# A change to a kernel

A Trainium2 kernel in raw Bass. Each change is traced through the code before it is run; then its result is given, and at the end why.

## The inputs

The reference program's inputs, by name, type and shape:

~~~text
L0_attn_x: float32 [4, 1024, 512]
L0_attn_qkv_w: float32 [1536, 512]
L0_attn_qkv_norm_w: float32 [512]
L0_attn_proj_w: float32 [512, 512]
L0_attn_proj_norm_w: float32 [512]
L0_attn_norm_w: float32 [512]
L0_attn_s: float32 [16]
L0_ffn_w_gate: float32 [2048, 512]
L0_ffn_w_up: float32 [2048, 512]
L0_ffn_w_down: float32 [512, 2048]
~~~

## The kernel

This version passes the check below. Parts that the changes do not touch are left out, as marked.

~~~python
import numpy as np
import concourse.bass as bass
from concourse import mybir
F32, F16, U32, I32 = mybir.dt.float32, mybir.dt.float16, mybir.dt.uint32, mybir.dt.int32
ALU = mybir.AluOpType
ACT = mybir.ActivationFunctionType
AX = mybir.AxisListType
P = 128
D = 512
KT = D // P
HEADS, HD = 16, 32
HPG = P // HD
GROUPS = HEADS // HPG
BATCH, SEQ = 4, 1024
TOK = BATCH * SEQ
BLK = 512
TPB = BLK // P
BPB = SEQ // BLK
NBLK = TOK // BLK
HALF = 2 * P
HID = 2048
HT = HID // P
NQ = 4
HPQ = HT // NQ
STEPS = 2 * GROUPS
LN_EPS, RMS_EPS, OUT_EPS = 1e-5, float(np.finfo(np.float32).eps), 1e-6
MAGIC = 1.5 * 2.0 ** 23
LEAST = 1e-12
X_SCALE = 2.0 ** 10
H_SCALE = 2.0 ** 9
QKV_SCALE = 2.0 ** -4
SCORE_SCALE = 2.0 ** -20
QL_SCALE = 2.0 ** -24
OUT_UNIT = 2.0 ** 32
class Count:
    def __init__(self, nc, name, per, before=0):
        self.sem, self.per, self.before = nc.alloc_semaphore(name), per, before
    def at(self, blk, k):
        if isinstance(blk, int):
            return self.before + self.per * blk + k
        return blk * self.per + (self.before + k)
def schedule():
    tiles = [[(kind, h) for h in range(HPQ * q, HPQ * (q + 1)) for kind in ("G", "U")] for q in range(NQ)]
    down = [[("D", q, c) for c in range(TPB)] for q in range(NQ)]
    def mix(q):
        return [x for n in range(TPB) for x in (*tiles[q][2 * n:2 * n + 2], down[q - 1][n])]
    fill = iter(tiles[0] + mix(1) + mix(2) + tiles[3] + down[2] + down[3])
    def f(n=1):
        return [next(fill) for _ in range(n)]
    seq = [("V", 0), ("V", 1), ("Q", 0), ("K", 0)]
    for s in range(STEPS):
        after = s == GROUPS
# ... lines 53 to 64 left out
    seq += f() + [("PJ", 3)] + f() + [("TH", 2), ("TH", 3)] + f()
    assert not list(fill)
    return seq
SEQUENCE = schedule()
FIRST_TILES = [("ST", 0), ("TX", 0), ("TX", 1), ("TH", 0), ("TH", 1),
               ("ST", 1), ("TX", 2), ("TX", 3), ("TH", 2), ("TH", 3)]
Y_ADDS = [it for it in SEQUENCE if it[0] in ("D", "PJ")]
POOLED = [it for it in SEQUENCE if it[0] in ("V", "Q", "K", "KT", "KV", "ZT", "PJ", "TX", "TH", "D")]
N_SHARED = 4
assert len(POOLED) % N_SHARED == 0
def build(nc, x, qkv_t, proj_t, gate_t, up_t, down_t, qn_w, on_w, pn_w, s_row, s_part, out):
    def sb(name, shape, dt):
        return nc.alloc_sbuf_tensor(name, shape, dt)
    wg = [sb(f"wg_{n}", [P, KT, HID], F16) for n in ("hi", "lo")]
    wu = [sb(f"wu_{n}", [P, KT, HID], F16) for n in ("hi", "lo")]
    wd = [sb(f"wd_{n}", [P, HT, D], F16) for n in ("hi", "lo")]
    wq = sb("wq", [P, KT, 3 * D], F16)
    wp = sb("wp", [P, KT, D], F16)
    arena = sb("arena", [P, 8192], F32)
    gated = [[arena[:, 2048 * b + 1024 * n:2048 * b + 1024 * (n + 1)].bitcast(F16)
              .rearrange("p (t n) -> p t n", t=HPQ) for n in range(2)] for b in range(2)]
    y = arena[:, 4096:6144].rearrange("p (c n) -> p c n", c=TPB)
# ... lines 87 to 92 left out
    xin = sb("xin", [P, 2, D], F32)
# ... lines 94 to 100 left out
    state = sb("state", [P, 2, GROUPS, P], F32)
# ... lines 102 to 106 left out
    mask = sb("mask", [P, HEADS, P], F32)
    lam_q = sb("lam_q", [P, GROUPS, P], F32)
    lam_k = sb("lam_k", [P, GROUPS, P], F32)
    diag = sb("diag", [P, P], F32)
    qn_b = sb("qn_b", [P, D], F32)
    on2_b = sb("on2_b", [P, D], F32)
    op_b = sb("op_b", [P, D], F32)
    ident = sb("ident", [P, P], F32)
    sr = sb("sr", [P, HEADS], F32)
    sp = sb("sp", [P, GROUPS], F32)
    head = sb("head", [P, 5, HEADS], F32)
    part = sb("part", [P, 6, GROUPS], F32)
    pm = sb("pm", [P, 16], F32)
    am = sb("am", [P, 16], F32)
    p2 = sb("p2", [P, 16], F32)
    ip = sb("ip", [P, 16], F32)
    ws = sb("ws", [P, 16], F32)
    sgate = sb("sgate", [P, NQ], F32)
    cu = sb("cu", [P, NQ], F32)
    cd = sb("cd", [P, NQ], F32)
    beta = sb("beta", [P, 16], F32)
    st6 = sb("st6", [P, 2, 6], F32)
    idle = sb("idle", [P, 1], F32)
    mv = sb("mv", [P, 2, 2], F32)
    var_ab = sb("var_ab", [P, 3, 2], F32)
    rs = sb("rs", [P, 2, 2], F32)
    mhalf = sb("mhalf", [P, 4], F32)
    nrm = sb("nrm", [P, 5, 2], F32)
    banks = [nc.alloc_psum_tensor(f"bank{n}", [P, 512], F32) for n in range(8)]
    b_gate, b_up, b_sc, b_o = banks[0], banks[1], banks[2], banks[3]
    shared = banks[4:8]
    def bank_of(it):
        return shared[POOLED.index(it) % N_SHARED]
    C = lambda name, per, before=0: Count(nc, name, per, before)
# ... lines 141 to 146 left out
    ve = {k: C("dve_" + k, n, b) for k, n, b in (
        ("V", 4, 0), ("Q", 8, 1), ("K", 8, 1), ("KT", 8, 1), ("KVM", 8, 1), ("S1", 8, 0), ("S2", 8, 0),
        ("SM", 16, 1), ("SL", 16, 0), ("OUT", 8, 1), ("SUM", 4, 1), ("U", 2, 0), ("ZN", 4, 0), ("Z", 4, 1),
        ("Y", 20, 21), ("XN", 4, 4), ("H", 4, 4), ("TX", 4, 4), ("TH", 4, 4), ("VAR", 2, 2),
        ("GT", 16, 1), ("GL", 16, 1), ("CHAIN", 12, 12))}
    po = {k: C("pool_" + k, n, b) for k, n, b in (("RS", 2, 2), ("R", 2, 0))}
    ld_x = [C(f"ld_x{n}", 32, 32) for n in range(2)]
    ld_y, st_y = C("ld_y", 16), C("st_y", 64, 16)
    def sem(name):
        return nc.alloc_semaphore(name)
    ld_tab, ld_proj, ld_rows = sem("ld_tab"), sem("ld_proj"), sem("ld_rows")
    ld_qkv = [sem(f"ld_qkv{n}") for n in range(KT)]
    ld_piece = [sem(f"ld_piece{n}") for n in range(3)]
    s_ident, s_iota, s_set, s_exp, s_mask, s_tab = (sem(n) for n in (
        "ident", "iota", "set", "exp", "masked", "tables"))
    s_pro, s_sum, s_tern, s_red, s_all, s_scale, s_whi, s_wlo, s_ones, s_ffn = (sem(n) for n in (
        "pro_chain", "beta_sum", "ternary", "piece_max", "piece_allmax", "piece_scale", "piece_hi",
        "piece_lo", "beta_total", "ffn_ready"))
    pieces = [(kind, q) for q in range(NQ) for kind in ("gate", "up", "down")]
    dram = {"gate": gate_t, "up": up_t, "down": down_t}
    def slot(n):
        return arena[:, 2048 * (n % 3):2048 * (n % 3 + 1)].rearrange("p (k n) -> p k n", k=4)
    def piece_parts(n):
        kind, q = pieces[n]
        if kind == "down":
            return [w[:, HPQ * q:HPQ * (q + 1), :] for w in wd]
        return [w[:, :, 512 * q:512 * (q + 1)] for w in (wg if kind == "gate" else wu)]
    def shared_free(it, blk, executed):
        order = [i for i in POOLED if i in executed]
        n, at = order.index(it), bank_of(it)
        for back in range(1, len(order) + 1):
            other = order[n - back]
            if bank_of(other) is at:
                wrapped = n - back < 0
                break
        if wrapped and isinstance(blk, int):
            return None
        cnt, k = {"D": lambda: (ve["Y"], Y_ADDS.index(other) + 1), "PJ": lambda: (ve["Y"], Y_ADDS.index(other) + 1),
                  "ZT": lambda: (ve["Z"], other[1] + 1), "KV": lambda: (ve["KVM"], other[1] + 1),
                  }.get(other[0], lambda: (ve[other[0]], other[1] + 1))()
        return cnt.sem, cnt.at(blk, k - (cnt.per if wrapped else 0))
    def tensor_item(e, it, blk, executed):
        kind = it[0]
        if kind in ("NA", "NR", "ST"):
            return
        if kind in ("V", "Q", "K", "KT", "KV", "ZT", "PJ", "TX", "TH", "D"):
            free = shared_free(it, blk, executed)
            if free:
                e.wait_ge(*free)
            bank = bank_of(it)
        def products(dst, lhs, rhs, start=True, stop=True):
            for n, (a, b) in enumerate(zip(lhs, rhs)):
                last = e.matmul(dst, a, b, start=start and n == 0, stop=stop and n == len(lhs) - 1)
            return last
# ... lines 201 to 206 left out
        elif kind in ("Q", "K"):
# ... lines 208 to 219 left out
            last.then_inc(pe["KT"].sem, 1)
# ... lines 221 to 230 left out
            e.wait_ge(ve["KT"].sem, ve["KT"].at(blk, s + 1))
# ... lines 232 to 265 left out
        elif kind in ("TX", "TH"):
# ... lines 267 to 272 left out
        elif kind in ("G", "U"):
            h = it[1]
            if (kind, h) == ("G", 0):
                e.wait_ge(ve["TX"].sem, ve["TX"].at(blk, 0))
                e.wait_ge(s_ffn, NQ)
            t = slice(P * h, P * (h + 1))
            w, bank, free = (wg, b_gate, ac["SILU"]) if kind == "G" else (wu, b_up, ve["GT"])
            e.wait_ge(free.sem, free.at(blk, h))
            products(bank[:, :], [w[n][:, k, t] for k in range(KT) for n in (0, 0, 1)],
                     [xt[n][:, k, :] for k in range(KT) for n in (0, 1, 0)]).then_inc(pe[kind].sem, 1)
        elif kind == "D":
            _, q, c = it
            e.wait_ge(ve["GL"].sem, ve["GL"].at(blk, HPQ * (q + 1)))
            g, t = gated[q % 2], slice(P * c, P * (c + 1))
            products(bank[:, :], [g[n][:, i, t] for i in range(HPQ) for n in (0, 0, 1)],
                     [wd[n][:, HPQ * q + i, :] for i in range(HPQ) for n in (0, 1, 0)]).then_inc(pe["D"].sem, 1)
    def scalar_item(e, it, blk):
        kind = it[0]
# ... lines 291 to 304 left out
            e.wait_ge(pe["KT"].sem, pe["KT"].at(blk, it[1] + 1))
            e.activation(kt[0][:, :], bank_of(it)[:, 0:HALF], ACT.Copy).then_inc(ac["KT"].sem, 1)
# ... lines 307 to 321 left out
        elif kind in ("TX", "TH"):
# ... lines 323 to 330 left out
            e.wait_ge(pe["G"].sem, pe["G"].at(blk, h + 1))
            e.wait_ge(ve["GL"].sem, ve["GL"].at(blk, h))
# ... lines 333 to 336 left out
            e.wait_ge(ve["GT"].sem, ve["GT"].at(blk, h + 1))
            e.activation(gated[q % 2][0][:, h % HPQ, :], sg[:, :], ACT.Copy).then_inc(ac["GH"].sem, 1)
    chain = [0]
    def vector_item(e, it, blk):
        kind = it[0]
        def lo(dst, src, scale, hi, ready, k):
            e.wait_ge(ready.sem, ready.at(blk, k))
            if scale == 1.0:
                return e.tensor_tensor(dst, src, hi, ALU.subtract)
            return e.scalar_tensor_tensor(out=dst, in0=src, scalar=scale, in1=hi, op0=ALU.mult, op1=ALU.subtract)
        def link(ins):
            chain[0] += 1
            ins.then_inc(ve["CHAIN"].sem, 1)
            e.wait_ge(ve["CHAIN"].sem, ve["CHAIN"].at(blk, chain[0]))
# ... lines 351 to 374 left out
            lo(kt[1][:, :], bank_of(it)[:, 0:HALF], 1.0, kt[0][:, :], ac["KT"], s + 1).then_inc(ve["KT"].sem, 1)
# ... lines 376 to 394 left out
                                   in1=kvm[:, 1, :], op0=ALU.mult, op1=ALU.add).then_inc(ve["S2"].sem, 1)
# ... lines 396 to 417 left out
                                   op0=ALU.mult, op1=ALU.add).then_inc(ve["U"].sem, 1)
# ... lines 419 to 426 left out
        elif kind in ("PJ", "D"):
# ... lines 428 to 467 left out
            e.wait_ge(pe["U"].sem, pe["U"].at(blk, h + 1))
            e.wait_ge(ac["SILU"].sem, ac["SILU"].at(blk, h + 1))
            e.scalar_tensor_tensor(out=sg[:, :], in0=b_up[:, :], scalar=cu[:, q:q + 1], in1=sg[:, :],
                                   op0=ALU.mult, op1=ALU.mult).then_inc(ve["GT"].sem, 1)
            lo(gated[q % 2][1][:, h % HPQ, :], sg[:, :], 1.0, gated[q % 2][0][:, h % HPQ, :], ac["GH"], h + 1)\
                .then_inc(ve["GL"].sem, 1)
    def pool_item(e, it, blk):
        if it[0] == "ST":
            e.wait_ge(ve["VAR"].sem, ve["VAR"].at(blk, it[1] + 1))
            e.tensor_tensor(rs[:, :, :], var_ab[:, 0:2, :], mhalf[:, :].rearrange("p (a b) -> p a b", a=2), ALU.pow)\
                .then_inc(po["RS"].sem, 1)
        elif it[0] == "NR":
            e.wait_ge(ve["U"].sem, ve["U"].at(blk, it[1] + 1))
            e.tensor_tensor(nrm[:, 4, :], nrm[:, 3, :], mhalf[:, 0:2], ALU.pow).then_inc(po["R"].sem, 1)
    def load_x(e, blk, row, c):
        if not (isinstance(blk, int) and c < 2):
            e.wait_ge(pe["TH"].sem, pe["TH"].at(blk, c - 1))
        src = x[bass.ds(row + P * c, P), :] if not isinstance(row, int) else x[row + P * c:row + P * (c + 1), :]
        e.dma_start(xin[:, c % 2, :], src).then_inc(ld_x[c % 2].sem, 16)
    def blocks(e, body, batch=None):
        with e.Fori(0, BATCH) as b:
            if batch:
                batch()
            with e.Fori(0, BPB) as hb:
                body(b * BPB + hb)
    with nc.Block() as block:
        @block.sync
        def _(e):
            e.sem_inc(st_y.sem, st_y.before)
            for c in range(2):
                load_x(e, -1, 0, c)
            for c in range(KT):
                e.dma_start(arena[:, 1536 * c:1536 * (c + 1)], qkv_t[:, 1536 * c:1536 * (c + 1)]).then_inc(ld_qkv[c], 16)
            e.dma_start(arena[:, 6144:8192], proj_t).then_inc(ld_proj, 16)
            for c in range(2, TPB):
                load_x(e, -1, 0, c)
            for n, (kind, q) in enumerate(pieces):
                if n < 3:
                    e.wait_ge(s_tern, KT)
                else:
                    e.wait_ge(s_wlo, n - 2)
                e.dma_start(slot(n), dram[kind][q, :, :, :]).then_inc(ld_piece[n % 3], 16)
            e.wait_ge(s_wlo, len(pieces))
            def body(blk):
                e.wait_ge(st_y.sem, st_y.at(blk, 0))
                e.dma_start(y[:, :, :], x[bass.ds(blk * BLK, BLK), :].rearrange("(c p) n -> p c n", p=P))\
                    .then_inc(ld_y.sem, 16)
                ahead = (blk + 1) % NBLK * BLK
                for c in range(TPB):
                    load_x(e, blk, ahead, c)
                for c in range(TPB):
                    k = max(n for n, it in enumerate(Y_ADDS) if it[-1] == c) + 1
                    e.wait_ge(ve["Y"].sem, ve["Y"].at(blk, k))
                    e.dma_start(out[bass.ds(blk * BLK + P * c, P), :], y[:, c, :]).then_inc(st_y.sem, 16)
            blocks(e, body)
            e.wait_ge(st_y.sem, st_y.at(NBLK, 0))
        @block.gpsimd
        def _(e):
            e.memset(ident[:, :], 0.0).then_inc(s_ident, 1)
            e.wait_ge(s_ident, 1)
            e.affine_select(out=ident[:, :], in_=ident[:, :], compare_op=ALU.not_equal, fill=1.0, base=0,
                            pattern=[[-1, P]], channel_multiplier=1).then_inc(s_ident, 1)
            e.memset(mhalf[:, :], -0.5).then_inc(s_ident, 1)
            e.iota(sm[:, 0, :].bitcast(I32), [[1, P]], base=0, channel_multiplier=-1).then_inc(s_iota, 1)
            e.iota(sm[:, 1, :].bitcast(I32), [[1, P]], base=0, channel_multiplier=0).then_inc(s_iota, 1)
            e.wait_ge(s_ident, 3)
            for it in FIRST_TILES[:5]:
                pool_item(e, it, -1)
            e.wait_ge(s_exp, 1)
            e.affine_select(out=mask[:, :, :], in_=mask[:, :, :], compare_op=ALU.is_ge, fill=0.0, base=0,
                            pattern=[[0, HEADS], [1, P]], channel_multiplier=-1).then_inc(s_mask, 1)
            for it in FIRST_TILES[5:]:
                pool_item(e, it, -1)
            for n in range(len(pieces)):
                e.wait_ge(s_red, n + 1)
                e.partition_all_reduce(am[:, n:n + 1], pm[:, n:n + 1], P, bass.bass_isa.ReduceOp.max).then_inc(s_all, 1)
            def body(blk):
                for it in SEQUENCE:
                    pool_item(e, it, blk)
            blocks(e, body)
        @block.scalar
        def _(e):
            e.sem_inc(ac["SILU"].sem, ac["SILU"].before)
            for dst, src in ((sr[:, :], s_row.partition_broadcast(P)), (sp[:, :], s_part)):
                e.dma_start(dst, src).then_inc(ld_tab, 16)
            for dst, src in ((qn_b[:, :], qn_w), (on2_b[:, :], on_w), (op_b[:, :], pn_w)):
                e.dma_start(dst, src.partition_broadcast(P)).then_inc(ld_rows, 16)
            e.wait_ge(s_set, 2)
            for h in range(HEADS):
                last = e.activation(mask[:, h, :], ramp_diff, ACT.Exp, scale=head[:, 0, h:h + 1],
                                    bias=head[:, 1, h:h + 1])
            last.then_inc(s_exp, 1)
            for j in range(GROUPS):
                e.activation(lam_q[:, j, :], ramp, ACT.Exp, scale=part[:, 0, j:j + 1], bias=part[:, 1, j:j + 1])
                e.activation(lam_k[:, j, :], ramp_back, ACT.Exp, scale=part[:, 0, j:j + 1], bias=part[:, 2, j:j + 1])
            e.activation(head[:, 2, :], head[:, 1, :], ACT.Exp, scale=-1.0)
            e.activation(part[:, 4, :], part[:, 0, :], ACT.Exp, scale=float(P))
            e.activation(part[:, 5, :], part[:, 2, :], ACT.Exp, scale=-1.0).then_inc(s_exp, 1)
            for it in FIRST_TILES:
                scalar_item(e, it, -1)
            for n in range(len(pieces)):
                e.wait_ge(s_scale, n + 1)
                e.activation(piece_parts(n)[0], slot(n), ACT.Copy, scale=ws[:, n:n + 1]).then_inc(s_whi, 1)
            def body(blk):
                for it in SEQUENCE:
                    scalar_item(e, it, blk)
            blocks(e, body)
        @block.tensor
        def _(e):
            e.sem_inc(pe["ZT"].sem, pe["ZT"].before)
            e.wait_ge(s_ident, 2)
            for it in FIRST_TILES[:5]:
                tensor_item(e, it, -1, FIRST_TILES)
            for n in range(2):
                e.wait_ge(s_sum, n + 1)
                e.matmul(b_gate[:, n:n + 1] if n == 0 else b_up[:, 0:1], state[:, 0, 0, :], beta[:, n:n + 1],
                         start=True, stop=True).then_inc(s_ones, 1)
            for it in FIRST_TILES[5:]:
                tensor_item(e, it, -1, FIRST_TILES)
            e.wait_ge(s_tab, 1)
            def body(blk):
                for it in SEQUENCE:
                    tensor_item(e, it, blk, SEQUENCE)
            blocks(e, body)
        @block.vector
        def _(e):
            done = [0]
            def link(ins):
                done[0] += 1
                ins.then_inc(s_pro, 1)
                e.wait_ge(s_pro, done[0])
# ... lines 599 to 604 left out
                e.memset(diag[r, r], 1.0)
            for name in ("Q", "K", "KT", "KVM", "SM", "OUT", "SUM", "Z", "Y", "GT", "GL"):
                e.sem_inc(ve[name].sem, ve[name].before)
            e.wait_ge(ld_tab, 32)
            e.tensor_scalar(head[:, 0, :], sr[:, :], -1.0, None, ALU.mult)
            e.tensor_scalar(part[:, 0, :], sp[:, :], -1.0, None, ALU.mult)
            e.tensor_scalar(head[:, 1, :], sr[:, :], 0.0, float(P - 1), ALU.min, ALU.mult)
# ... lines 612 to 614 left out
            e.tensor_scalar(ramp_diff, sm[:, 0, :].bitcast(I32), 0.0, None, ALU.max)
            e.tensor_scalar(ramp_back, sm[:, 1, :].bitcast(I32), -1.0, float(P), ALU.mult, ALU.add)
            e.tensor_copy(ramp, sm[:, 1, :].bitcast(I32)).then_inc(s_set, 1)
            e.wait_ge(ld_rows, 48)
            e.tensor_reduce(am[:, 12:13], qn_b[:, :], axis=AX.X, op=ALU.max, apply_absolute_value=True)
            link(e.tensor_reduce(am[:, 13:14], op_b[:, :], axis=AX.X, op=ALU.max, apply_absolute_value=True))
            def power(a, b):
                link(e.tensor_scalar(am[:, a:b], am[:, a:b], LEAST, None, ALU.max))
                link(e.tensor_scalar(p2[:, a:b].bitcast(U32), am[:, a:b].bitcast(U32), 0x7F800000, None, ALU.bitwise_and))
                link(e.reciprocal(ip[:, a:b], p2[:, a:b]))
            power(12, 14)
            link(e.tensor_scalar(qn_b[:, :], qn_b[:, :], ip[:, 12:13], H_SCALE, ALU.mult, ALU.mult))
            for it in FIRST_TILES[:5]:
                vector_item(e, it, -1)
            link(e.tensor_tensor(op_b[:, :], op_b[:, :], on2_b[:, :], ALU.mult))
            e.tensor_scalar(op_b[:, :], op_b[:, :], ip[:, 13:14], H_SCALE, ALU.mult, ALU.mult)
            e.tensor_tensor(on2_b[:, :], on2_b[:, :], on2_b[:, :], ALU.mult)
            for c in range(KT):
                e.wait_ge(ld_qkv[c], 16)
                last = e.tensor_reduce(beta[:, 12 + c:13 + c], arena[:, 1536 * c:1536 * (c + 1)], axis=AX.X,
                                       op=ALU.add, apply_absolute_value=True)
            link(last)
            e.tensor_reduce(beta[:, 0:1], beta[:, 12:16], axis=AX.X, op=ALU.add).then_inc(s_sum, 1)
            e.wait_ge(ld_proj, 16)
            e.tensor_reduce(beta[:, 1:2], arena[:, 6144:8192], axis=AX.X, op=ALU.add,
                            apply_absolute_value=True).then_inc(s_sum, 1)
            e.wait_ge(s_ones, 2)
            link(e.tensor_scalar(beta[:, 2:3], b_gate[:, 0:1], 1.0 / (3 * D * D), 1e-5, ALU.mult, ALU.max))
            link(e.tensor_scalar(beta[:, 3:4], b_up[:, 0:1], 1.0 / (D * D), 1e-5, ALU.mult, ALU.max))
            link(e.reciprocal(beta[:, 4:6], beta[:, 2:4]))
            for a in range(KT + 1):
                lo_, hi_ = (1536 * a, 1536 * (a + 1)) if a < KT else (6144, 8192)
                w, sc = arena[:, lo_:hi_], beta[:, 4:5] if a < KT else beta[:, 5:6]
                dst = wq[:, a, :] if a < KT else wp[:, :, :].rearrange("p k n -> p (k n)")
                link(e.tensor_scalar(w, w, sc, MAGIC, ALU.mult, ALU.add))
                link(e.tensor_scalar(w, w, -MAGIC, 1.0, ALU.add, ALU.min))
                e.tensor_scalar(dst, w, -1.0, None, ALU.max).then_inc(s_tern, 1)
            link(e.tensor_scalar(beta[:, 6:7], beta[:, 2:3], p2[:, 12:13], 1.0 / H_SCALE, ALU.mult, ALU.mult))
            e.tensor_scalar(beta[:, 8:9], beta[:, 3:4], p2[:, 13:14], 1.0 / H_SCALE, ALU.mult, ALU.mult)
            link(e.tensor_scalar(beta[:, 7:8], beta[:, 6:7], beta[:, 6:7], OUT_UNIT * HD ** -0.5, ALU.mult, ALU.mult))
            e.wait_ge(s_exp, 2)
            link(e.tensor_scalar(head[:, 3, :], head[:, 2, :], beta[:, 6:7], beta[:, 7:8], ALU.mult, ALU.mult))
            e.tensor_scalar(lam_q[:, :, :], lam_q[:, :, :], QL_SCALE, None, ALU.mult)
            e.tensor_scalar(lam_k[:, :, :], lam_k[:, :, :], QKV_SCALE, None, ALU.mult)
            e.wait_ge(s_mask, 1)
            e.tensor_scalar(mask[:, :, :], mask[:, :, :], SCORE_SCALE, None, ALU.mult).then_inc(s_tab, 1)
            for it in FIRST_TILES[5:]:
                vector_item(e, it, -1)
            for n in range(len(pieces) + 1):
                if n < len(pieces):
                    e.wait_ge(ld_piece[n % 3], 16 * (n // 3 + 1))
                    e.tensor_reduce(pm[:, n:n + 1], slot(n), axis=AX.XY, op=ALU.max,
                                    apply_absolute_value=True).then_inc(s_red, 1)
                if n:
                    m = n - 1
                    e.wait_ge(s_all, m + 1)
                    power(m, m + 1)
                    e.tensor_scalar(ws[:, m:m + 1], ip[:, m:m + 1], 2.0 ** 14, None, ALU.mult).then_inc(s_scale, 1)
                    e.wait_ge(s_scale, m + 1)
                    hi_part, lo_part = piece_parts(m)
                    e.wait_ge(s_whi, m + 1)
                    e.scalar_tensor_tensor(out=lo_part, in0=slot(m), scalar=ws[:, m:m + 1], in1=hi_part,
                                           op0=ALU.mult, op1=ALU.subtract).then_inc(s_wlo, 1)
            for q in range(NQ):
                g, u, d = 3 * q, 3 * q + 1, 3 * q + 2
                last = e.tensor_scalar(sgate[:, q:q + 1], p2[:, g:g + 1], 2.0 ** -24, None, ALU.mult)
                if q == 0:
                    last.then_inc(ve["CHAIN"].sem, 2)
                e.tensor_scalar(cu[:, q:q + 1], ip[:, g:g + 1], 2.0 ** -29, None, ALU.mult)
                link(e.tensor_scalar(cd[:, q:q + 1], p2[:, g:g + 1], p2[:, u:u + 1], 2.0 ** -9, ALU.mult, ALU.mult))
                e.tensor_scalar(cd[:, q:q + 1], cd[:, q:q + 1], p2[:, d:d + 1], None, ALU.mult).then_inc(s_ffn, 1)
            e.wait_ge(s_ffn, NQ)
            def body(blk):
                chain[0] = 0
                for it in SEQUENCE:
                    vector_item(e, it, blk)
                assert chain[0] == ve["CHAIN"].per
            blocks(e, body, lambda: e.memset(state[:, 0, :, :], 0.0))
def kernel(L0_attn_x, L0_attn_qkv_w, L0_attn_qkv_norm_w, L0_attn_proj_w, L0_attn_proj_norm_w,
           L0_attn_norm_w, L0_attn_s, L0_ffn_w_gate, L0_ffn_w_up, L0_ffn_w_down):
    import concourse.bacc as bacc
    from concourse.bass_utils import run_bass_kernel_spmd
    def a(t):
        return np.asarray(t)
    hidden = lambda w: a(w).T.reshape(KT, P, NQ, HID // NQ).transpose(2, 1, 0, 3)
    arrays = {
        "x": a(L0_attn_x).reshape(TOK, D),
        "qkv_t": a(L0_attn_qkv_w).T.reshape(KT, P, 3 * D).transpose(1, 0, 2).reshape(P, KT * 3 * D),
        "proj_t": a(L0_attn_proj_w).T.reshape(KT, P, D).transpose(1, 0, 2).reshape(P, KT * D),
        "gate_t": hidden(L0_ffn_w_gate),
        "up_t": hidden(L0_ffn_w_up),
        "down_t": a(L0_ffn_w_down).T.reshape(NQ, HPQ, P, D).transpose(0, 2, 1, 3),
        "qn_w": a(L0_attn_qkv_norm_w), "on_w": a(L0_attn_norm_w), "pn_w": a(L0_attn_proj_norm_w),
        "s_row": a(L0_attn_s),
        "s_part": np.repeat(a(L0_attn_s).reshape(GROUPS, HPG).T, HD, axis=0),
    }
    arrays = {n: np.ascontiguousarray(t) for n, t in arrays.items()}
    nc = bacc.Bacc("TRN2", target_bir_lowering=False, num_devices=1)
    aps = [nc.dram_tensor(n, t.shape, mybir.dt.from_np(t.dtype), kind="ExternalInput").ap() for n, t in arrays.items()]
    out = nc.dram_tensor("out", (TOK, D), F32, kind="ExternalOutput").ap()
    build(nc, *aps, out)
    r = run_bass_kernel_spmd(nc, [arrays], core_ids=[0])
    return r.results[0]["out"].reshape(BATCH, SEQ, D)
~~~

## The check

Each version is built for the chip and then run in the instruction-level simulator with its race detector on. The run must end, and the outputs must be finite and agree with the reference within bounds. A version can fail by a data race, a semaphore race, a deadlock, NaN or inf, wrong values, a read of memory that it has not written, or a refusal by the build. The simulator fills memory that was never written with NaN and refuses most reads of bytes that still belong to an earlier tile.

## Change 1, to the kernel above

~~~diff
--- before.py
+++ after.py
@@ -23,6 +23,7 @@
 NQ = 4
 HPQ = HT // NQ
 STEPS = 2 * GROUPS
+SMALL = 276
 LN_EPS, RMS_EPS, OUT_EPS = 1e-5, float(np.finfo(np.float32).eps), 1e-6
 MAGIC = 1.5 * 2.0 ** 23
 LEAST = 1e-12
@@ -65,7 +66,32 @@
     seq += f() + [("PJ", 3)] + f() + [("TH", 2), ("TH", 3)] + f()
     assert not list(fill)
     return seq
+def with_weights(seq):
+    out, n = [], 0
+    parts = [(w, i) for i in range(len(PIECES)) for w in ("WA", "WB", "WC")]
+    parts = [("WA", 0), ("WA", 1)] + [x for i in range(len(PIECES)) for x in
+                                      (("WB", i), *([("WA", i + 2)] if i + 2 < len(PIECES) else []), ("WC", i))]
+    early = parts.index(("WC", 1)) + 1
+    fills = 0
+    for it in seq:
+        if it == ("G", 0):
+            out += parts[:early]
+            n = early
+        if it[0] in ("G", "U", "D"):
+            fills += 1
+            want = min(len(parts), early + (fills * (len(parts) - early) + WEIGHT_FILLS - 1) // WEIGHT_FILLS)
+            out += parts[n:want]
+            n = max(n, want)
+        out.append(it)
+    for q in range(NQ):
+        for kind, it in (("gate", ("G", HPQ * q)), ("up", ("U", HPQ * q)), ("down", ("D", q, 0))):
+            assert out.index(("WC", PIECES.index((kind, q)))) < out.index(it), (kind, q)
+    return out
 SEQUENCE = schedule()
+PIECES = [("gate", 0), ("up", 0), ("gate", 1), ("up", 1), ("down", 0), ("gate", 2), ("up", 2), ("down", 1),
+          ("gate", 3), ("up", 3), ("down", 2), ("down", 3)]
+WEIGHT_FILLS = 36
+SEQUENCE_0 = with_weights(SEQUENCE)
 FIRST_TILES = [("ST", 0), ("TX", 0), ("TX", 1), ("TH", 0), ("TH", 1),
                ("ST", 1), ("TX", 2), ("TX", 3), ("TH", 2), ("TH", 3)]
 Y_ADDS = [it for it in SEQUENCE if it[0] in ("D", "PJ")]
@@ -80,6 +106,7 @@
     wd = [sb(f"wd_{n}", [P, HT, D], F16) for n in ("hi", "lo")]
     wq = sb("wq", [P, KT, 3 * D], F16)
     wp = sb("wp", [P, KT, D], F16)
+    stage = sb("stage", [P, 2, 4, 512], F32)
     arena = sb("arena", [P, 8192], F32)
     gated = [[arena[:, 2048 * b + 1024 * n:2048 * b + 1024 * (n + 1)].bitcast(F16)
               .rearrange("p (t n) -> p t n", t=HPQ) for n in range(2)] for b in range(2)]
@@ -112,26 +139,34 @@
     on2_b = sb("on2_b", [P, D], F32)
     op_b = sb("op_b", [P, D], F32)
     ident = sb("ident", [P, P], F32)
-    sr = sb("sr", [P, HEADS], F32)
-    sp = sb("sp", [P, GROUPS], F32)
-    head = sb("head", [P, 5, HEADS], F32)
-    part = sb("part", [P, 6, GROUPS], F32)
-    pm = sb("pm", [P, 16], F32)
-    am = sb("am", [P, 16], F32)
-    p2 = sb("p2", [P, 16], F32)
-    ip = sb("ip", [P, 16], F32)
-    ws = sb("ws", [P, 16], F32)
-    sgate = sb("sgate", [P, NQ], F32)
-    cu = sb("cu", [P, NQ], F32)
-    cd = sb("cd", [P, NQ], F32)
-    beta = sb("beta", [P, 16], F32)
-    st6 = sb("st6", [P, 2, 6], F32)
-    idle = sb("idle", [P, 1], F32)
-    mv = sb("mv", [P, 2, 2], F32)
-    var_ab = sb("var_ab", [P, 3, 2], F32)
-    rs = sb("rs", [P, 2, 2], F32)
-    mhalf = sb("mhalf", [P, 4], F32)
-    nrm = sb("nrm", [P, 5, 2], F32)
+    small, used = sb("small", [P, SMALL], F32), [0]
+    def table(*shape):
+        start = used[0]
+        used[0] += int(np.prod(shape))
+        assert used[0] <= SMALL
+        flat = small[:, start:used[0]]
+        return flat if len(shape) == 1 else flat.rearrange("p (a b) -> p a b", a=shape[0])
+    sr = table(HEADS)
+    sp = table(GROUPS)
+    head = table(4, HEADS)
+    part = table(6, GROUPS)
+    pm = table(16)
+    am = table(16)
+    p2 = table(16)
+    ip = table(16)
+    ws = table(16)
+    sgate = table(NQ)
+    cu = table(NQ)
+    cd = table(NQ)
+    keep = table(2, NBLK)
+    beta = table(16)
+    st6 = table(2, 6)
+    idle = table(1)
+    mv = table(2, 2)
+    var_ab = table(3, 2)
+    rs = table(2, 2)
+    mhalf = table(4)
+    nrm = table(5, 2)
     banks = [nc.alloc_psum_tensor(f"bank{n}", [P, 512], F32) for n in range(8)]
     b_gate, b_up, b_sc, b_o = banks[0], banks[1], banks[2], banks[3]
     shared = banks[4:8]
@@ -148,29 +183,31 @@
         ("V", 4, 0), ("Q", 8, 1), ("K", 8, 1), ("KT", 8, 1), ("KVM", 8, 1), ("S1", 8, 0), ("S2", 8, 0),
         ("SM", 16, 1), ("SL", 16, 0), ("OUT", 8, 1), ("SUM", 4, 1), ("U", 2, 0), ("ZN", 4, 0), ("Z", 4, 1),
         ("Y", 20, 21), ("XN", 4, 4), ("H", 4, 4), ("TX", 4, 4), ("TH", 4, 4), ("VAR", 2, 2),
-        ("GT", 16, 1), ("GL", 16, 1), ("CHAIN", 12, 12))}
+        ("GT", 16, 1), ("GL", 16, 1), ("CHAIN", 12, 12), ("KEEP", 1, 0))}
     po = {k: C("pool_" + k, n, b) for k, n, b in (("RS", 2, 2), ("R", 2, 0))}
     ld_x = [C(f"ld_x{n}", 32, 32) for n in range(2)]
     ld_y, st_y = C("ld_y", 16), C("st_y", 64, 16)
     def sem(name):
         return nc.alloc_semaphore(name)
-    ld_tab, ld_proj, ld_rows = sem("ld_tab"), sem("ld_proj"), sem("ld_rows")
+    ld_qn, ld_on = sem("ld_qn"), sem("ld_on")
+    ld_tab, ld_proj = sem("ld_tab"), sem("ld_proj")
     ld_qkv = [sem(f"ld_qkv{n}") for n in range(KT)]
-    ld_piece = [sem(f"ld_piece{n}") for n in range(3)]
+    ld_piece = [sem(f"ld_piece{n}") for n in range(2)]
     s_ident, s_iota, s_set, s_exp, s_mask, s_tab = (sem(n) for n in (
         "ident", "iota", "set", "exp", "masked", "tables"))
-    s_pro, s_sum, s_tern, s_red, s_all, s_scale, s_whi, s_wlo, s_ones, s_ffn = (sem(n) for n in (
+    s_pro, s_sum, s_tern, s_red, s_all, s_scale, s_whi, s_wlo, s_ones, s_abs, s_clip = (sem(n) for n in (
         "pro_chain", "beta_sum", "ternary", "piece_max", "piece_allmax", "piece_scale", "piece_hi",
-        "piece_lo", "beta_total", "ffn_ready"))
-    pieces = [(kind, q) for q in range(NQ) for kind in ("gate", "up", "down")]
+        "piece_lo", "beta_total", "beta_part", "clipped"))
     dram = {"gate": gate_t, "up": up_t, "down": down_t}
     def slot(n):
-        return arena[:, 2048 * (n % 3):2048 * (n % 3 + 1)].rearrange("p (k n) -> p k n", k=4)
+        return stage[:, n % 2, :, :]
     def piece_parts(n):
-        kind, q = pieces[n]
+        kind, q = PIECES[n]
         if kind == "down":
             return [w[:, HPQ * q:HPQ * (q + 1), :] for w in wd]
         return [w[:, :, 512 * q:512 * (q + 1)] for w in (wg if kind == "gate" else wu)]
+    def ahead(blk):
+        return isinstance(blk, int) and blk < 0
     def shared_free(it, blk, executed):
         order = [i for i in POOLED if i in executed]
         n, at = order.index(it), bank_of(it)
@@ -179,7 +216,7 @@
             if bank_of(other) is at:
                 wrapped = n - back < 0
                 break
-        if wrapped and isinstance(blk, int):
+        if wrapped and ahead(blk):
             return None
         cnt, k = {"D": lambda: (ve["Y"], Y_ADDS.index(other) + 1), "PJ": lambda: (ve["Y"], Y_ADDS.index(other) + 1),
                   "ZT": lambda: (ve["Z"], other[1] + 1), "KV": lambda: (ve["KVM"], other[1] + 1),
@@ -187,8 +224,6 @@
         return cnt.sem, cnt.at(blk, k - (cnt.per if wrapped else 0))
     def tensor_item(e, it, blk, executed):
         kind = it[0]
-        if kind in ("NA", "NR", "ST"):
-            return
         if kind in ("V", "Q", "K", "KT", "KV", "ZT", "PJ", "TX", "TH", "D"):
             free = shared_free(it, blk, executed)
             if free:
@@ -274,7 +309,8 @@
             h = it[1]
             if (kind, h) == ("G", 0):
                 e.wait_ge(ve["TX"].sem, ve["TX"].at(blk, 0))
-                e.wait_ge(s_ffn, NQ)
+            if h % HPQ == 0:
+                e.wait_ge(s_wlo, PIECES.index(("gate" if kind == "G" else "up", h // HPQ)) + 1)
             t = slice(P * h, P * (h + 1))
             w, bank, free = (wg, b_gate, ac["SILU"]) if kind == "G" else (wu, b_up, ve["GT"])
             e.wait_ge(free.sem, free.at(blk, h))
@@ -283,6 +319,8 @@
         elif kind == "D":
             _, q, c = it
             e.wait_ge(ve["GL"].sem, ve["GL"].at(blk, HPQ * (q + 1)))
+            if c == 0:
+                e.wait_ge(s_wlo, PIECES.index(("down", q)) + 1)
             g, t = gated[q % 2], slice(P * c, P * (c + 1))
             products(bank[:, :], [g[n][:, i, t] for i in range(HPQ) for n in (0, 0, 1)],
                      [wd[n][:, HPQ * q + i, :] for i in range(HPQ) for n in (0, 1, 0)]).then_inc(pe["D"].sem, 1)
@@ -479,46 +517,54 @@
         elif it[0] == "NR":
             e.wait_ge(ve["U"].sem, ve["U"].at(blk, it[1] + 1))
             e.tensor_tensor(nrm[:, 4, :], nrm[:, 3, :], mhalf[:, 0:2], ALU.pow).then_inc(po["R"].sem, 1)
+    def rows(start, n):
+        return slice(start, start + n) if isinstance(start, int) else bass.ds(start, n)
     def load_x(e, blk, row, c):
-        if not (isinstance(blk, int) and c < 2):
+        if not (ahead(blk) and c < 2):
             e.wait_ge(pe["TH"].sem, pe["TH"].at(blk, c - 1))
-        src = x[bass.ds(row + P * c, P), :] if not isinstance(row, int) else x[row + P * c:row + P * (c + 1), :]
-        e.dma_start(xin[:, c % 2, :], src).then_inc(ld_x[c % 2].sem, 16)
-    def blocks(e, body, batch=None):
-        with e.Fori(0, BATCH) as b:
-            if batch:
-                batch()
-            with e.Fori(0, BPB) as hb:
-                body(b * BPB + hb)
+        e.dma_start(xin[:, c % 2, :], x[rows(row + P * c, P), :]).then_inc(ld_x[c % 2].sem, 16)
+    def blocks(e, body, first=1):
+        for blk in range(first):
+            body(blk)
+        with e.Fori(first, NBLK) as blk:
+            body(blk)
     with nc.Block() as block:
         @block.sync
         def _(e):
             e.sem_inc(st_y.sem, st_y.before)
             for c in range(2):
                 load_x(e, -1, 0, c)
+            e.dma_start(qn_b[:, :], qn_w.partition_broadcast(P)).then_inc(ld_qn, 16)
             for c in range(KT):
                 e.dma_start(arena[:, 1536 * c:1536 * (c + 1)], qkv_t[:, 1536 * c:1536 * (c + 1)]).then_inc(ld_qkv[c], 16)
             e.dma_start(arena[:, 6144:8192], proj_t).then_inc(ld_proj, 16)
             for c in range(2, TPB):
                 load_x(e, -1, 0, c)
-            for n, (kind, q) in enumerate(pieces):
-                if n < 3:
+            e.dma_start(on2_b[:, :], on_w.partition_broadcast(P)).then_inc(ld_on, 16)
+            e.dma_start(op_b[:, :], pn_w.partition_broadcast(P)).then_inc(ld_on, 16)
+            def load_piece(n):
+                kind, q = PIECES[n]
+                if n >= 2:
+                    e.wait_ge(s_wlo, n - 1)
+                e.dma_start(slot(n), dram[kind][q, :, :, :]).then_inc(ld_piece[n % 2], 16)
+            for n in range(2):
+                load_piece(n)
+            def body(blk):
+                if isinstance(blk, int):
                     e.wait_ge(s_tern, KT)
-                else:
-                    e.wait_ge(s_wlo, n - 2)
-                e.dma_start(slot(n), dram[kind][q, :, :, :]).then_inc(ld_piece[n % 3], 16)
-            e.wait_ge(s_wlo, len(pieces))
-            def body(blk):
                 e.wait_ge(st_y.sem, st_y.at(blk, 0))
-                e.dma_start(y[:, :, :], x[bass.ds(blk * BLK, BLK), :].rearrange("(c p) n -> p c n", p=P))\
+                e.dma_start(y[:, :, :], x[rows(blk * BLK, BLK), :].rearrange("(c p) n -> p c n", p=P))\
                     .then_inc(ld_y.sem, 16)
-                ahead = (blk + 1) % NBLK * BLK
+                if isinstance(blk, int):
+                    for n in range(2, len(PIECES)):
+                        load_piece(n)
+                row = (blk + 1) % NBLK * BLK
                 for c in range(TPB):
-                    load_x(e, blk, ahead, c)
+                    load_x(e, blk, row, c)
                 for c in range(TPB):
                     k = max(n for n, it in enumerate(Y_ADDS) if it[-1] == c) + 1
                     e.wait_ge(ve["Y"].sem, ve["Y"].at(blk, k))
-                    e.dma_start(out[bass.ds(blk * BLK + P * c, P), :], y[:, c, :]).then_inc(st_y.sem, 16)
+                    e.dma_start(out[rows(blk * BLK + P * c, P), :], y[:, c, :]).then_inc(st_y.sem, 16)
             blocks(e, body)
             e.wait_ge(st_y.sem, st_y.at(NBLK, 0))
         @block.gpsimd
@@ -538,11 +584,13 @@
                             pattern=[[0, HEADS], [1, P]], channel_multiplier=-1).then_inc(s_mask, 1)
             for it in FIRST_TILES[5:]:
                 pool_item(e, it, -1)
-            for n in range(len(pieces)):
-                e.wait_ge(s_red, n + 1)
-                e.partition_all_reduce(am[:, n:n + 1], pm[:, n:n + 1], P, bass.bass_isa.ReduceOp.max).then_inc(s_all, 1)
             def body(blk):
-                for it in SEQUENCE:
+                for it in SEQUENCE_0 if isinstance(blk, int) else SEQUENCE:
+                    if it[0] == "WA":
+                        n = it[1]
+                        e.wait_ge(s_red, n + 1)
+                        e.partition_all_reduce(am[:, n:n + 1], pm[:, n:n + 1], P, bass.bass_isa.ReduceOp.max)\
+                            .then_inc(s_all, 1)
                     pool_item(e, it, blk)
             blocks(e, body)
         @block.scalar
@@ -550,8 +598,6 @@
             e.sem_inc(ac["SILU"].sem, ac["SILU"].before)
             for dst, src in ((sr[:, :], s_row.partition_broadcast(P)), (sp[:, :], s_part)):
                 e.dma_start(dst, src).then_inc(ld_tab, 16)
-            for dst, src in ((qn_b[:, :], qn_w), (on2_b[:, :], on_w), (op_b[:, :], pn_w)):
-                e.dma_start(dst, src.partition_broadcast(P)).then_inc(ld_rows, 16)
             e.wait_ge(s_set, 2)
             for h in range(HEADS):
                 last = e.activation(mask[:, h, :], ramp_diff, ACT.Exp, scale=head[:, 0, h:h + 1],
@@ -563,13 +609,32 @@
             e.activation(head[:, 2, :], head[:, 1, :], ACT.Exp, scale=-1.0)
             e.activation(part[:, 4, :], part[:, 0, :], ACT.Exp, scale=float(P))
             e.activation(part[:, 5, :], part[:, 2, :], ACT.Exp, scale=-1.0).then_inc(s_exp, 1)
-            for it in FIRST_TILES:
+            for it in FIRST_TILES[:5]:
                 scalar_item(e, it, -1)
-            for n in range(len(pieces)):
-                e.wait_ge(s_scale, n + 1)
-                e.activation(piece_parts(n)[0], slot(n), ACT.Copy, scale=ws[:, n:n + 1]).then_inc(s_whi, 1)
+            for c in range(KT + 1):
+                e.wait_ge(ld_qkv[c] if c < KT else ld_proj, 16)
+                a, n = (1536 * c, 1536) if c < KT else (6144, 2048)
+                dst = wq[:, c, :] if c < KT else wp[:, :, :].rearrange("p k n -> p (k n)")
+                e.activation(dst, arena[:, a:a + n], ACT.Abs, accum_out=beta[:, 12 + c:13 + c] if c < KT else beta[:, 1:2])\
+                    .then_inc(s_abs, 1)
+            e.wait_ge(s_exp, 2)
+            e.activation(lam_q[:, :, :], lam_q[:, :, :], ACT.Copy, scale=QL_SCALE)
+            e.activation(lam_k[:, :, :], lam_k[:, :, :], ACT.Copy, scale=QKV_SCALE)
+            e.wait_ge(s_mask, 1)
+            e.activation(mask[:, :, :], mask[:, :, :], ACT.Copy, scale=SCORE_SCALE).then_inc(s_tab, 1)
+            for c in range(KT + 1):
+                e.wait_ge(s_clip, c + 1)
+                a, n = (1536 * c, 1536) if c < KT else (6144, 2048)
+                dst = wq[:, c, :] if c < KT else wp[:, :, :].rearrange("p k n -> p (k n)")
+                e.activation(dst, arena[:, a:a + n], ACT.Copy, bias=-MAGIC).then_inc(s_tern, 1)
+            for it in FIRST_TILES[5:]:
+                scalar_item(e, it, -1)
             def body(blk):
-                for it in SEQUENCE:
+                for it in SEQUENCE_0 if isinstance(blk, int) else SEQUENCE:
+                    if it[0] == "WB":
+                        n = it[1]
+                        e.wait_ge(s_scale, n + 1)
+                        e.activation(piece_parts(n)[0], slot(n), ACT.Copy, scale=ws[:, n:n + 1]).then_inc(s_whi, 1)
                     scalar_item(e, it, blk)
             blocks(e, body)
         @block.tensor
@@ -585,10 +650,11 @@
             for it in FIRST_TILES[5:]:
                 tensor_item(e, it, -1, FIRST_TILES)
             e.wait_ge(s_tab, 1)
+            e.wait_ge(s_tern, KT + 1)
             def body(blk):
                 for it in SEQUENCE:
                     tensor_item(e, it, blk, SEQUENCE)
-            blocks(e, body)
+            blocks(e, body, first=0)
         @block.vector
         def _(e):
             done = [0]
@@ -605,6 +671,7 @@
                 e.memset(diag[r, r], 1.0)
             for name in ("Q", "K", "KT", "KVM", "SM", "OUT", "SUM", "Z", "Y", "GT", "GL"):
                 e.sem_inc(ve[name].sem, ve[name].before)
+            vector_item(e, FIRST_TILES[0], -1)
             e.wait_ge(ld_tab, 32)
             e.tensor_scalar(head[:, 0, :], sr[:, :], -1.0, None, ALU.mult)
             e.tensor_scalar(part[:, 0, :], sp[:, :], -1.0, None, ALU.mult)
@@ -615,81 +682,88 @@
             e.tensor_scalar(ramp_diff, sm[:, 0, :].bitcast(I32), 0.0, None, ALU.max)
             e.tensor_scalar(ramp_back, sm[:, 1, :].bitcast(I32), -1.0, float(P), ALU.mult, ALU.add)
             e.tensor_copy(ramp, sm[:, 1, :].bitcast(I32)).then_inc(s_set, 1)
-            e.wait_ge(ld_rows, 48)
-            e.tensor_reduce(am[:, 12:13], qn_b[:, :], axis=AX.X, op=ALU.max, apply_absolute_value=True)
-            link(e.tensor_reduce(am[:, 13:14], op_b[:, :], axis=AX.X, op=ALU.max, apply_absolute_value=True))
             def power(a, b):
                 link(e.tensor_scalar(am[:, a:b], am[:, a:b], LEAST, None, ALU.max))
                 link(e.tensor_scalar(p2[:, a:b].bitcast(U32), am[:, a:b].bitcast(U32), 0x7F800000, None, ALU.bitwise_and))
                 link(e.reciprocal(ip[:, a:b], p2[:, a:b]))
-            power(12, 14)
+            e.wait_ge(ld_qn, 16)
+            link(e.tensor_reduce(am[:, 12:13], qn_b[:, :], axis=AX.X, op=ALU.max, apply_absolute_value=True))
+            power(12, 13)
             link(e.tensor_scalar(qn_b[:, :], qn_b[:, :], ip[:, 12:13], H_SCALE, ALU.mult, ALU.mult))
-            for it in FIRST_TILES[:5]:
+            for it in FIRST_TILES[1:5]:
                 vector_item(e, it, -1)
-            link(e.tensor_tensor(op_b[:, :], op_b[:, :], on2_b[:, :], ALU.mult))
-            e.tensor_scalar(op_b[:, :], op_b[:, :], ip[:, 13:14], H_SCALE, ALU.mult, ALU.mult)
-            e.tensor_tensor(on2_b[:, :], on2_b[:, :], on2_b[:, :], ALU.mult)
-            for c in range(KT):
-                e.wait_ge(ld_qkv[c], 16)
-                last = e.tensor_reduce(beta[:, 12 + c:13 + c], arena[:, 1536 * c:1536 * (c + 1)], axis=AX.X,
-                                       op=ALU.add, apply_absolute_value=True)
-            link(last)
+            e.wait_ge(s_abs, KT)
             e.tensor_reduce(beta[:, 0:1], beta[:, 12:16], axis=AX.X, op=ALU.add).then_inc(s_sum, 1)
-            e.wait_ge(ld_proj, 16)
-            e.tensor_reduce(beta[:, 1:2], arena[:, 6144:8192], axis=AX.X, op=ALU.add,
-                            apply_absolute_value=True).then_inc(s_sum, 1)
+            e.wait_ge(s_abs, KT + 1)
+            e.sem_inc(s_sum, 1)
             e.wait_ge(s_ones, 2)
             link(e.tensor_scalar(beta[:, 2:3], b_gate[:, 0:1], 1.0 / (3 * D * D), 1e-5, ALU.mult, ALU.max))
             link(e.tensor_scalar(beta[:, 3:4], b_up[:, 0:1], 1.0 / (D * D), 1e-5, ALU.mult, ALU.max))
             link(e.reciprocal(beta[:, 4:6], beta[:, 2:4]))
-            for a in range(KT + 1):
-                lo_, hi_ = (1536 * a, 1536 * (a + 1)) if a < KT else (6144, 8192)
-                w, sc = arena[:, lo_:hi_], beta[:, 4:5] if a < KT else beta[:, 5:6]
-                dst = wq[:, a, :] if a < KT else wp[:, :, :].rearrange("p k n -> p (k n)")
+            for c in range(KT + 1):
+                a, n = (1536 * c, 1536) if c < KT else (6144, 2048)
+                w, sc = arena[:, a:a + n], beta[:, 4:5] if c < KT else beta[:, 5:6]
                 link(e.tensor_scalar(w, w, sc, MAGIC, ALU.mult, ALU.add))
-                link(e.tensor_scalar(w, w, -MAGIC, 1.0, ALU.add, ALU.min))
-                e.tensor_scalar(dst, w, -1.0, None, ALU.max).then_inc(s_tern, 1)
+                e.tensor_scalar(w, w, MAGIC + 1.0, MAGIC - 1.0, ALU.min, ALU.max).then_inc(s_clip, 1)
+            for it in FIRST_TILES[5:]:
+                vector_item(e, it, -1)
+            e.sem_inc(ve["CHAIN"].sem, ve["CHAIN"].before - chain[0])
+            e.wait_ge(ld_on, 32)
+            link(e.tensor_reduce(am[:, 13:14], op_b[:, :], axis=AX.X, op=ALU.max, apply_absolute_value=True))
+            power(13, 14)
+            link(e.tensor_tensor(op_b[:, :], op_b[:, :], on2_b[:, :], ALU.mult))
+            e.tensor_scalar(op_b[:, :], op_b[:, :], ip[:, 13:14], H_SCALE, ALU.mult, ALU.mult)
+            e.tensor_tensor(on2_b[:, :], on2_b[:, :], on2_b[:, :], ALU.mult)
             link(e.tensor_scalar(beta[:, 6:7], beta[:, 2:3], p2[:, 12:13], 1.0 / H_SCALE, ALU.mult, ALU.mult))
             e.tensor_scalar(beta[:, 8:9], beta[:, 3:4], p2[:, 13:14], 1.0 / H_SCALE, ALU.mult, ALU.mult)
             link(e.tensor_scalar(beta[:, 7:8], beta[:, 6:7], beta[:, 6:7], OUT_UNIT * HD ** -0.5, ALU.mult, ALU.mult))
             e.wait_ge(s_exp, 2)
-            link(e.tensor_scalar(head[:, 3, :], head[:, 2, :], beta[:, 6:7], beta[:, 7:8], ALU.mult, ALU.mult))
-            e.tensor_scalar(lam_q[:, :, :], lam_q[:, :, :], QL_SCALE, None, ALU.mult)
-            e.tensor_scalar(lam_k[:, :, :], lam_k[:, :, :], QKV_SCALE, None, ALU.mult)
-            e.wait_ge(s_mask, 1)
-            e.tensor_scalar(mask[:, :, :], mask[:, :, :], SCORE_SCALE, None, ALU.mult).then_inc(s_tab, 1)
-            for it in FIRST_TILES[5:]:
-                vector_item(e, it, -1)
-            for n in range(len(pieces) + 1):
-                if n < len(pieces):
-                    e.wait_ge(ld_piece[n % 3], 16 * (n // 3 + 1))
+            e.tensor_scalar(head[:, 3, :], head[:, 2, :], beta[:, 6:7], beta[:, 7:8], ALU.mult, ALU.mult)
+            for n in range(NBLK):
+                bound = 0.0 if n % BPB == 0 else float(np.finfo(np.float32).max)
+                e.memset(keep[:, 0, n:n + 1], -bound)
+                e.memset(keep[:, 1, n:n + 1], bound)
+            link(e.memset(state[:, 0, :, :], 0.0))
+            def weights(it):
+                n = it[1]
+                kind, q = PIECES[n]
+                if it[0] == "WA":
+                    e.wait_ge(ld_piece[n % 2], 16 * (n // 2 + 1))
                     e.tensor_reduce(pm[:, n:n + 1], slot(n), axis=AX.XY, op=ALU.max,
                                     apply_absolute_value=True).then_inc(s_red, 1)
-                if n:
-                    m = n - 1
-                    e.wait_ge(s_all, m + 1)
-                    power(m, m + 1)
-                    e.tensor_scalar(ws[:, m:m + 1], ip[:, m:m + 1], 2.0 ** 14, None, ALU.mult).then_inc(s_scale, 1)
-                    e.wait_ge(s_scale, m + 1)
-                    hi_part, lo_part = piece_parts(m)
-                    e.wait_ge(s_whi, m + 1)
-                    e.scalar_tensor_tensor(out=lo_part, in0=slot(m), scalar=ws[:, m:m + 1], in1=hi_part,
+                elif it[0] == "WB":
+                    e.wait_ge(s_all, n + 1)
+                    power(n, n + 1)
+                    if kind == "gate":
+                        e.tensor_scalar(sgate[:, q:q + 1], p2[:, n:n + 1], 2.0 ** -24, None, ALU.mult)
+                        e.tensor_scalar(cu[:, q:q + 1], ip[:, n:n + 1], 2.0 ** -29, None, ALU.mult)
+                    if kind == "down":
+                        g, u = PIECES.index(("gate", q)), PIECES.index(("up", q))
+                        link(e.tensor_scalar(cd[:, q:q + 1], p2[:, g:g + 1], p2[:, u:u + 1], None, ALU.mult))
+                        e.tensor_scalar(cd[:, q:q + 1], cd[:, q:q + 1], p2[:, n:n + 1], 2.0 ** -9, ALU.mult, ALU.mult)
+                    e.tensor_scalar(ws[:, n:n + 1], ip[:, n:n + 1], 2.0 ** 14, None, ALU.mult).then_inc(s_scale, 1)
+                else:
+                    e.wait_ge(s_scale, n + 1)
+                    e.wait_ge(s_whi, n + 1)
+                    hi_part, lo_part = piece_parts(n)
+                    e.scalar_tensor_tensor(out=lo_part, in0=slot(n), scalar=ws[:, n:n + 1], in1=hi_part,
                                            op0=ALU.mult, op1=ALU.subtract).then_inc(s_wlo, 1)
-            for q in range(NQ):
-                g, u, d = 3 * q, 3 * q + 1, 3 * q + 2
-                last = e.tensor_scalar(sgate[:, q:q + 1], p2[:, g:g + 1], 2.0 ** -24, None, ALU.mult)
-                if q == 0:
-                    last.then_inc(ve["CHAIN"].sem, 2)
-                e.tensor_scalar(cu[:, q:q + 1], ip[:, g:g + 1], 2.0 ** -29, None, ALU.mult)
-                link(e.tensor_scalar(cd[:, q:q + 1], p2[:, g:g + 1], p2[:, u:u + 1], 2.0 ** -9, ALU.mult, ALU.mult))
-                e.tensor_scalar(cd[:, q:q + 1], cd[:, q:q + 1], p2[:, d:d + 1], None, ALU.mult).then_inc(s_ffn, 1)
-            e.wait_ge(s_ffn, NQ)
             def body(blk):
                 chain[0] = 0
-                for it in SEQUENCE:
-                    vector_item(e, it, blk)
+                if not isinstance(blk, int):
+                    e.wait_ge(ve["S2"].sem, ve["S2"].at(blk, 0))
+                    e.tensor_scalar(state[:, 0, :, :].rearrange("p j n -> p (j n)"),
+                                    state[:, 0, :, :].rearrange("p j n -> p (j n)"),
+                                    keep[:, 0, bass.ds(blk, 1)], keep[:, 1, bass.ds(blk, 1)], ALU.max, ALU.min)\
+                        .then_inc(ve["KEEP"].sem, 1)
+                    e.wait_ge(ve["KEEP"].sem, ve["KEEP"].at(blk, 1))
+                for it in SEQUENCE_0 if isinstance(blk, int) else SEQUENCE:
+                    if it[0] in ("WA", "WB", "WC"):
+                        weights(it)
+                    else:
+                        vector_item(e, it, blk)
                 assert chain[0] == ve["CHAIN"].per
-            blocks(e, body, lambda: e.memset(state[:, 0, :, :], 0.0))
+            blocks(e, body)
 def kernel(L0_attn_x, L0_attn_qkv_w, L0_attn_qkv_norm_w, L0_attn_proj_w, L0_attn_proj_norm_w,
            L0_attn_norm_w, L0_attn_s, L0_ffn_w_gate, L0_ffn_w_up, L0_ffn_w_down):
     import concourse.bacc as bacc
@@ -709,7 +783,7 @@
         "s_part": np.repeat(a(L0_attn_s).reshape(GROUPS, HPG).T, HD, axis=0),
     }
     arrays = {n: np.ascontiguousarray(t) for n, t in arrays.items()}
-    nc = bacc.Bacc("TRN2", target_bir_lowering=False, num_devices=1)
+    nc = bacc.Bacc("TRN2", target_bir_lowering=False, num_devices=1, dynamic_dma_scratch_size=64)
     aps = [nc.dram_tensor(n, t.shape, mybir.dt.from_np(t.dtype), kind="ExternalInput").ap() for n, t in arrays.items()]
     out = nc.dram_tensor("out", (TOK, D), F32, kind="ExternalOutput").ap()
     build(nc, *aps, out)
~~~

### Trace

1. The hunks in order.
 - `SMALL`, `with_weights`, `PIECES`, `SEQUENCE_0`: weight preparation items WA, WB and WC are woven into block 0.
 - `stage` is a new 16 KiB weight buffer. Small tables move into `small`, `head` drops from 5 rows to 4, and `keep` is new.
 - Semaphores: `KEEP` (per 1, before 0), `ld_qn`, `ld_on`, `s_abs`, `s_clip`; `ld_piece` goes to two; `s_ffn` and `ld_rows` are gone.
 - `ahead` replaces the int test. G, U and D wait on `s_wlo`.
 - `blocks` unrolls block 0 and loops `Fori(first, NBLK)`; the batch memset is removed. The tensor engine uses first=0.
 - Sync reorders its loads. Pool and scalar take WA and WB. Scalar takes the Abs sums, scalings and ternary casts. Vector gets clips, `keep`, `weights` and the state clamp.
 - The build call sets the DMA scratch to 64.

2. Table space. 16+4+64+24 = 108; five 16s bring 188; 12 brings 200; `keep` 216; `beta` 232; `st6` 244; `idle` 245; `mv` 249; `var_ab` 255; `rs` 259; `mhalf` 263; `nrm` 273. This is under 276. The printed uses of `head` reach row 3 only. `stage` adds 16384 bytes, and the smaller scratch frees nearly the same (the Trainium skill's SBUF page gives a 16 KiB carveout). The whole total cannot be formed because allocations are left out.

3. Does `with_weights` pass its asserts? `parts` has 36 entries and `early` is 8. Before fill f, 8+ceil(28f/36) parts are out. WC(4) needs 17 parts, reached at f=11, and ("D",0,0) is fill 11, with parts placed before the append. WC(7) needs 26, f=22, and ("D",1,0) is fill 23. WC(9) needs 32, f=30, and ("U",12) is fill 34. WC(10) and WC(11) are out by f=36, before D of q=2 at fill 41. The asserts hold.

4. Staging slots. `load_piece(n)` waits `s_wlo >= n-1`, so pieces 0..n-2 are finished. For n=2 that is piece 0, the previous user of slot 0. For n=11 it is pieces 0..9, including slot 1's piece 9. The scalar read of the slot precedes the WC through `s_whi`, and the max read precedes it on the vector queue and through `s_all`. The slots hold.

5. Can sync starve the next block's `xin`? `load_x` for block 1 comes after `load_piece(11)`, hence after WC(9) at fill 30. TX of the next block overwrites the operand of G and U, whose last fill is 40. The position of the ST items is in left-out lines of `schedule`, so this stays open and carries no verdict.

6. The prelude. Scalar `Abs` waits each load, sums into `beta`, and signals `s_abs`. Vector multiplies and clips to MAGIC-1..MAGIC+1, and scalar subtracts MAGIC, giving -1, 0, 1. The `y` load waits `s_tern >= 4`, covering arena columns up to 6144. Tensor waits `s_tern >= 5` before any block item. Values and lifetimes agree.

7. The `s_sum` pair. The first increment is on `tensor_reduce(beta[:, 0:1], ...)`, then come `e.wait_ge(s_abs, KT + 1)` and `e.sem_inc(s_sum, 1)`. Can the bare increment arrive first and satisfy tensor's wait for 1? The PSUM page of the Trainium skill says sequencer-only semaphore operations do not wait for engine completion. If `s_abs` is already 5, the reduce may be in flight. In practice the fifth `Abs` covers 2048 elements after the fourth, far longer than a reduce of four. It is a possible fault whose report depends on how `sem_inc` is modelled.

8. CHAIN. Prelude links wait for at(-1,k) = k. The added increment is 12 minus `chain[0]`, leaving 12. Block 0 waits at 12+1 onward, and block 1 at 24+1. `weights` uses the `s_pro` link with its own count, so neither count drifts.

9. `cu`, `sgate` and `cd` are written in WB before the `ws` instruction whose increment of `s_scale` both scalar and vector wait for. For a down piece the final `cd` write also precedes it. `keep` and the state memset end in a link. Nothing is read unwritten.

10. The state clamp. For even blk `keep` is -0 and 0, so max then min gives 0. For odd blk it is the fp32 range, so the state passes. Block 0 starts from the linked memset. `S2.at(blk,0)` is 8 at blk=1, which is reached after block 0's eight increments.

11. Now `KEEP` by hand. The lines are `.then_inc(ve["KEEP"].sem, 1)` and `e.wait_ge(ve["KEEP"].sem, ve["KEEP"].at(blk, 1))`, both under `if not isinstance(blk, int)`. Block 0 is unrolled with blk = 0, an int, so it makes no increment. The loop starts at blk = 1. `at` for a register returns `blk * self.per + (self.before + k)` = 1*1 + (0+1) = 2. Before the clamp the semaphore is 0, and after it 1. The wait asks for 2.

12. Does anything else supply the missing 1? The prelude's `sem_inc` list names Q, K, KT, KVM, SM, OUT, SUM, Z, Y, GT, GL; `KEEP` is absent, and `before` is 0. No other printed line raises it. The left-out lines are unchanged, and the name did not exist before. A middle trip would want 5 with 4 given. Every trip is one short, and the first never ends.

13. Consequence. The vector engine stops at the head of block 1. Tensor, scalar, pool and sync then exhaust what does not depend on it. The wait concerns one engine and its own count, so it holds on every schedule.

14. Ranking. The `KEEP` shortfall is certain once block 1 begins. The `s_sum` ordering of step 7 lies earlier but is only possible. The ST position of step 5, if bad, would also be a deadlock. The forecast is a hang at the first looped block.

Verdict before the run: it deadlocks (chance of passing: 4 in 100).

### Result

The version failed with a semaphore race.

~~~text
SemaphoreRace: DVE (I-2561) increments semaphore 172:beta_sum from 1 to 2 and is not ordered after PE (I-946)'s wait for it >= 1, which can be met by DVE (I-2559) (incremented it to 1) and also by this update: on hardware the wait may pass after either.
~~~

## Trying a fix

Step 7 found it: DVE I-2559 is the reduce raising `beta_sum` to 1, I-2561 the bare increment to 2, PE I-946 the wait for 1. The increment must follow the reduce's completion. Step 11's `KEEP` shortfall is mended too: trip `blk` has made `blk` increments.

~~~diff
--- before.py
+++ after.py
@@ -696,4 +696,5 @@
             e.tensor_reduce(beta[:, 0:1], beta[:, 12:16], axis=AX.X, op=ALU.add).then_inc(s_sum, 1)
             e.wait_ge(s_abs, KT + 1)
+            e.wait_ge(s_sum, 1)
             e.sem_inc(s_sum, 1)
             e.wait_ge(s_ones, 2)
@@ -757,5 +758,5 @@
                                     keep[:, 0, bass.ds(blk, 1)], keep[:, 1, bass.ds(blk, 1)], ALU.max, ALU.min)\
                         .then_inc(ve["KEEP"].sem, 1)
-                    e.wait_ge(ve["KEEP"].sem, ve["KEEP"].at(blk, 1))
+                    e.wait_ge(ve["KEEP"].sem, ve["KEEP"].at(blk, 0))
                 for it in SEQUENCE_0 if isinstance(blk, int) else SEQUENCE:
                     if it[0] in ("WA", "WB", "WC"):
~~~

The vector engine now sees the reduce's increment before it adds the second, so the wait for 1 can be met only by the reduce. `KEEP.at(blk, 0)` is 1 at the first trip and 7 at the last, exactly what has been given. No space is added. What remains is a fault hidden behind the early stop, such as the unseen ST position of step 5 or an unseen reader of `state`. Chance of passing: 77 in 100.

The patched version deadlocked.

~~~text
DeadlockException: Deadlock detected!
simulate(): machine quiescent with 20 timeline(s) still parked — deadlock:
  core 0 I-232: parked on SemWait { wait: SyncWait { sync_type: semaphore, id: 174, ant_name: Some("piece_max"), wait_mode: sem_ge_imm, wait_value: Some(3), wait_reg: None }, receive_overhead_ns: 35 }
  core 0 I-234: parked on DeviceAcquire { device: Engine { engine: Pool, component: WAIT_STAGE }, role: OTHER, parts: DeviceParts { mask: 65535, mode: 0 } }
  core 0 I-236: parked on DeviceAcquire { device: Engine { engine: Pool, component: WAIT_STAGE }, role: OTHER, parts: DeviceParts { mask: 65535, mode: 0 } }
  core 0 I-238: parked on DeviceAcquire { device: Engine { engine: Pool, component: WAIT_STAGE }, role: OTHER, parts: DeviceParts { mask: 65535, mode: 0 } }
[cut]
~~~

### A second try, on top of the first

The `beta_sum` race is gone; a fault that it hid now shows. In the message, cut after four of its 20 parked timelines, I-232 waits for `piece_max` >= 3, which is the Pool's wait for piece 2; I-234, I-236 and I-238 are held at its wait stage. `parts` puts ("WB", 0), ("WA", 2), ("WC", 0) in that order. The vector engine's WA 2 waits for `ld_piece[0]` >= 32. `load_piece(2)` refills slot 0 only after `s_wlo` >= 1, which WC 0 gives, and WC 0 stands behind WA 2 on the same queue. A ring of waits results, for every i. With two slots, WC i must precede WA i+2. The line in `with_weights` is the place: loosening the sync wait would overwrite a live slot.

~~~diff
--- before.py
+++ after.py
@@ -71,5 +71,5 @@
     parts = [(w, i) for i in range(len(PIECES)) for w in ("WA", "WB", "WC")]
     parts = [("WA", 0), ("WA", 1)] + [x for i in range(len(PIECES)) for x in
-                                      (("WB", i), *([("WA", i + 2)] if i + 2 < len(PIECES) else []), ("WC", i))]
+                                      (("WB", i), ("WC", i), *([("WA", i + 2)] if i + 2 < len(PIECES) else []))]
     early = parts.index(("WC", 1)) + 1
     fills = 0
~~~

Each slot is now released before its next maximum is awaited, so the ring opens. `early` becomes 7; fill f has 7 + ceil(29f/36) parts out. The tight assert, WC 4 before ("D", 0, 0), needs 16 by fill 11 and gets 16; WC 7 needs 25 by fill 23 and gets 26. The risks left are the unseen ST position, since `load_x` follows WC 9 at fill 29, and the looped blocks, not yet reached. Chance of passing: 77 in 100.

The patched version passed the check.

The run confirms the three hunks together, though none was passed alone; the patched version was not run on a chip. The patch cures the faults. Vector's bare increment now waits for the reduce, and WA i+2 for WC i; no part of the change is lost. The first try's "must follow" is too strong: following the tensor engine's wait would also do. "for every i" holds only for i up to 9, because `parts` ends at WA 11.

## Why change 1 failed

With increments of 1, as here, an increment that a `wait_ge` did not count is safe only when it is ordered after that wait or after the increments that the wait counted. Before the change both increments rode on vector reduces; the Trainium skill's PSUM page calls that queue strict FIFO and says that engine-attached updates fire on completion.

On a chip the overtaking increment could let the first matmul read `beta[:, 0:1]` too early and give a wrong scale; not run.

For the second fault: a queue cannot wait for a load that its own later item must release.

The trace in hindsight. Step 7 found the pair but discounted it with "far longer than a reduce of four". That assumes the vector engine reaches the reduce at the fourth `Abs`. It first runs `vector_item` for `FIRST_TILES[1:5]`, so all five may be finished. Step 14 then ranked it below `KEEP`, although no order edge exists on any schedule and the prelude comes first.

Step 4 checked slot reuse but not the order of items on the vector queue. Step 13's claim that the vector engine stops at the head of block 1, and step 14's forecast of a hang there, are therefore false: it stops in block 0, by the order in `parts` and the Pool's unmet wait for piece 2 in the second run.

Steps 11 and 12 hold by the arithmetic. That hang was never run, because `KEEP` was mended in the first try, before any run reached block 1; the patched version passes with `at(blk, 0)`.

To carry over. When an increment moves to another instruction, such as a bare `sem_inc`, take every wait on that semaphore that does not count it, and check that the increment is ordered after that wait or after the increments that the wait counts, without relying on durations. When staged loads are interleaved, check that no item waits for a load whose slot is freed only by a later item of the same engine.
